# A change to a kernel

A Trainium2 kernel in raw Bass. Each change is traced through the code before it is run; then its result is given, and at the end why.

## The inputs

From the reference program:

~~~python
kernel_name = 'mk_audio_tower_d2_tok_audfeat768_r4_a84fa1'
~~~

The reference program's inputs, by name, type and shape:

~~~text
x: float32 [16, 256, 192]
L0_tok_w: float32 [192, 1]
L0_tok_b: float32 [1]
L0_attn_Wq: float32 [192, 192]
L0_attn_bq: float32 [192]
L0_attn_Wk: float32 [192, 192]
L0_attn_bk: float32 [192]
L0_attn_Wv: float32 [192, 192]
L0_attn_bv: float32 [192]
L0_attn_Wo: float32 [192, 192]
L0_attn_bo: float32 [192]
L0_attn_ws: float32 [16]
L0_attn_bs: float32 [1]
L0_ffn_W1: float32 [768, 192]
L0_ffn_b1: float32 [768]
L0_ffn_W2: float32 [192, 768]
L0_ffn_b2: float32 [192]
L0_ffn_s_gelu: float32 []
L0_ffn_s_out: float32 []
L1_attn_Wq: float32 [192, 192]
L1_attn_bq: float32 [192]
L1_attn_Wk: float32 [192, 192]
L1_attn_bk: float32 [192]
L1_attn_Wv: float32 [192, 192]
L1_attn_bv: float32 [192]
L1_attn_Wo: float32 [192, 192]
L1_attn_bo: float32 [192]
L1_ffn_W1: float32 [16, 192, 192]
L1_ffn_b1: float32 [16, 192]
L1_ffn_W2: float32 [16, 192, 192]
L1_ffn_b2: float32 [16, 192]
L1_ffn_Wg: float32 [16, 192]
L1_ffn_bg: float32 [16]
~~~

## The kernel

This version passes the check below. Parts that the changes do not touch are left out, as marked.

~~~python
from contextlib import ExitStack
import concourse.bass as bass
from concourse import mybir
F32 = mybir.dt.float32
BF16 = mybir.dt.bfloat16
I32 = mybir.dt.int32
U32 = mybir.dt.uint32
U8 = mybir.dt.uint8
ALU = mybir.AluOpType
ACT = mybir.ActivationFunctionType
AX = mybir.AxisListType
RMAX = bass.bass_isa.ReduceOp.max
B, N, D = 16, 256, 192
KEEP = int(round(N * 0.7))
TA = 128
TB = KEEP - TA
TILES = ((0, TA), (1, TB))
HEADS, HD = 12, 16
DA, DB = 128, D - 128
SLOTS = B + 2
ROWS = 2 * SLOTS
UA = KEEP
UB = (KEEP + 1) // 2
UNITS = UA + UB
UG = 16
GROUPS = -(-UNITS // UG)
BODY = 2 * GROUPS
DVE_UNITS = 10
CHUNK = 4
CHUNKS = -(-GROUPS // CHUNK)
PT_COLS = GROUPS * 128
VC = HD + 1
EPS = 1e-5
HID = 4 * D
HT = HID // 128
HW = HT * KEEP
C2 = 1.4426950408889634
ROUNDS = HEADS // 4
PAIRS = HEADS // 2
EXPERTS = 16
XT = (B * KEEP + EXPERTS * 127) // 128
MAGIC = 1.5 * 2.0 ** 23
def build(nc, I, out):
    ctx = ExitStack()
    with ctx:
        def sb(name, shape, dt=F32):
            return ctx.enter_context(nc.sbuf_tensor(name, shape, dt))
        def ps(name):
            return ctx.enter_context(nc.psum_tensor(name, [128, 512], F32))
        def sem(name):
            return ctx.enter_context(nc.semaphore(name))
        resid = sb("resid", [128, SLOTS, 2, D])
# ... lines 53 to 63 left out
        def carve(shape):
            size = 1
            for n in shape[1:]:
                size *= n
            a = shared[0:shape[0], carved[0]:carved[0] + size]
            carved[0] += size
            if len(shape) == 2:
                return a
            names = "abc"[:len(shape) - 1]
            dims = {c: n for c, n in zip(names[1:], shape[2:])}
            return a.rearrange(f"p ({' '.join(names)}) -> p {' '.join(names)}", **dims)
# ... lines 75 to 130 left out
        psum = ctx.enter_context(nc.psum_tensor("psum", [128, 8 * 512], F32))
        bank_k0, bank_k1, bank_s0, bank_s1, bank_pta, bank_ptb, bank_pre, bank_out = (
            psum[:, 512 * n:512 * n + 512] for n in range(8))
# ... lines 134 to 139 left out
        ctx1 = work[:, 2 * B * D + 16 * KEEP:2 * B * D + 19 * KEEP]
# ... lines 141 to 147 left out
        KE = 2 * B * EXPERTS
# ... lines 149 to 176 left out
        xs_dram = nc.dram_tensor("xs_dram", (XT * 128, D), F32, kind="Internal").ap()
        ys_dram = nc.dram_tensor("ys_dram", (XT * 128, D), F32, kind="Internal").ap()
# ... lines 179 to 194 left out
        xqT = [[sb(f"xqT{n}a", [DA, KEEP], BF16), sb(f"xqT{n}b", [DB, KEEP], BF16)] for n in range(2)]
# ... lines 196 to 203 left out
        scores_dram = nc.dram_tensor("scores_dram", (2 * B, 128), F32, kind="Internal").ap()
# ... lines 205 to 276 left out
        xqT_psum = sem("xqT_psum")
        xqT_ready = sem("xqT_ready")
        qkv_psum = sem("qkv_psum")
        qkv_out = sem("qkv_out")
# ... lines 281 to 287 left out
        pair_pt = sem("pair_pt")
        ctx1_psum = sem("ctx1_psum")
        ctx1_out = sem("ctx1_out")
# ... lines 291 to 293 left out
        proj1_psum = sem("proj1_psum")
        added1 = sem("added1")
# ... lines 296 to 321 left out
        def units(g):
            return min(UG, UNITS - g * UG)
        def parts(g, lo, hi):
            hi = min(hi, units(g))
            cut = min(max(UA - g * UG, lo), hi)
            return [(h, a, e) for h, a, e in ((0, lo, cut), (1, cut, hi)) if e > a]
        def sums(eng, dst, k, q, g, lo, hi):
            for h, a, e in parts(g, lo, hi):
                ins = eng.tensor_tensor(
                    dst[:, a * KEEP:e * KEEP].rearrange("p (u s) -> p u s", s=KEEP),
                    k[:, h * KEEP:(h + 1) * KEEP].unsqueeze(1).to_broadcast([128, e - a, KEEP]),
                    q[:, g * UG + a:g * UG + e].unsqueeze(2).to_broadcast([128, e - a, KEEP]), ALU.add)
            return ins
        def staged(eng, step, lags, count=B):
            ahead, behind = lags
            first = max(4, behind + behind % 2)
            last = count - ahead - (count - ahead) % 2
            for i in range(first):
                step(i, i % 2)
            with eng.Fori(first // 2, last // 2) as j:
                for par in range(2):
                    step(2 * j + par, par)
            for i in range(last, count + behind):
                step(i, i % 2)
        def real(b, count=B):
            return not isinstance(b, int) or 0 <= b < count
        def need(eng, sem, value):
            if not isinstance(value, int) or value > 0:
                eng.wait_ge(sem, value)
        @block.sync
        def _(sp):
# ... lines 353 to 386 left out
            sp.dma_start(wg[1][DB:DB + 1, :], I["L1_ffn_bg"].rearrange("(o d) -> o d", o=1)).then_inc(e_loaded, 16)
            sp.wait_ge(added1, 2 * B)
            for dst, wt, bias in ((ew1, "L1_ffn_W1T", "L1_ffn_b1"), (ew2, "L1_ffn_W2T", "L1_ffn_b2")):
                for r, (lo, hi) in enumerate(((0, DA), (DA, D))):
# ... lines 391 to 394 left out
            def expert_step(i, par):
                if real(i, XT):
                    need(sp, exT_psum, i - 1)
                    sp.dma_start(xs[par][:, :], xs_dram[bass.ds(128 * i, 128), :]).then_inc(xs_loaded[par], 16)
                if real(i - 4, XT):
                    sp.wait_ge(ey_ready, i - 3)
                    sp.dma_start(ys_dram[bass.ds(128 * (i - 4), 128), :], ey[par][:, :]).then_inc(ys_stored[par], 16)
            staged(sp, expert_step, (0, 4), XT)
            for b in range(B):
                sp.wait_ge(summed, b + 1)
                for t, rows in TILES:
                    sp.dma_start(out[b, t * TA:t * TA + rows, :], resid[0:rows, b + 1, t, :]).then_inc(stored, 16)
            sp.wait_ge(stored, 16 * 2 * B)
        @block.gpsimd
        def _(pool):
            step = [0]
            def chain(ins):
                step[0] += 1
                ins.then_inc(const_step, 1)
                pool.wait_ge(const_step, step[0])
# ... lines 415 to 445 left out
            def pool_sums(b, par, g):
                n = b * GROUPS + g
                if g == 0:
                    pool.wait_ge(q_ready, b + 1)
                    pool.wait_ge(k_ready, b + 1)
                pool.wait_ge(tanh_done, n + 1)
                sums(pool, args[(par * GROUPS + g) % 2], k_sb[par], q_cols[par], g, DVE_UNITS, UG).then_inc(args_pool, 1)
# ... lines 453 to 460 left out
            def chain1(ins):
                at[0] += 1
                ins.then_inc(w1_step, 1)
                pool.wait_ge(w1_step, at[0])
# ... lines 465 to 485 left out
            for t, rows in TILES:
                r = resid[0:rows, 1:B + 1, t, :]
                pool.tensor_tensor(r, r, bo1[0:rows, :].unsqueeze(1).to_broadcast([rows, B, D]), ALU.add).then_inc(bo_added, 1)
            pool.wait_ge(added1, 2 * B)
            pool.memset(lower[:, :], 1.0)
            pool.memset(ones[:, :], 1.0)
# ... lines 492 to 523 left out
        def _(act):
# ... lines 525 to 556 left out
            def exps(n, slot):
                act.wait_ge(smax_done, n + 1)
                act.wait_ge(turned, n + 1)
                act.activation(p_sb[slot][:, :], s_sb[slot][:, :], ACT.Exp, bias=s_min[slot][:, :],
                               scale=-1.0).then_inc(exp_done, 1)
# ... lines 562 to 577 left out
            def ffn_step(i, par):
                if real(i + 1):
# ... lines 580 to 582 left out
                    x = fx[1 - par]
                    act.activation(x[0][:, :], bank_pre[:, 0:KEEP], ACT.Copy)
                    act.activation(x[1][:, :], bank_pre[0:DB, KEEP:2 * KEEP], ACT.Copy).then_inc(f_xT_ready, 1)
                if real(i):
                    if not isinstance(i, int) or i >= 2:
# ... lines 588 to 595 left out
            ffn_step(-1, 1)
            staged(act, ffn_step, (1, 0))
            act.wait_ge(var_ready, 3)
            act.activation(std[:, :], var[:, :], ACT.Sqrt).then_inc(std_ready, 1)
            act.preload_act_table_set("exp_and_others")
            def attn1_step(b, par):
                for u in range(PAIRS):
                    n, slot = PAIRS * b + u, u % 2
                    m = n - 2
                    if real(m, PAIRS * B):
                        uu, pp = ((u - 2), par) if u >= 2 else (u - 2 + PAIRS, 1 - par)
                        act.wait_ge(pair_turned, m + 1)
                        cols = slice(2 * uu * KEEP, 2 * uu * KEEP + 2 * KEEP)
                        act.activation(pt1[pp][0][:, cols], bank_pt[0][:, 0:2 * KEEP], ACT.Copy)
                        act.activation(pt1[pp][1][0:TB, cols], bank_pt[1][0:TB, 0:2 * KEEP], ACT.Copy).then_inc(pair_pt, 1)
                    if real(n, PAIRS * B):
                        act.wait_ge(pair_neg, n + 1)
                        need(act, pair_clipped, n - 1)
                        for e in range(2):
                            for t in range(2):
                                c = 2 * e + t
                                ins = act.activation(y1[slot][:, c * KEEP:(c + 1) * KEEP], pair_banks[slot][:, e, t, :],
                                                     ACT.Identity, bias=pneg[slot][:, c:c + 1], scale=C2 * 2.0 ** 23)
                        ins.then_inc(pair_scaled, 1)
                    if u == 3 and real(b + 1):
                        k_out(b + 1, 1 - par)
            def k_out(c, par):
                act.wait_ge(qkv_psum, 4 * c + 2)
                for r in range(2):
                    ins = act.activation(k1[par][:, r, :], bank_pre[:, r * KEEP:(r + 1) * KEEP],
                                         ACT.Identity, bias=bqk1[1][:, r:r + 1], scale=x_scale[:, :])
                ins.then_inc(qkv_out, 1)
            act.wait_ge(x3_step, 2)
            k_out(0, 0)
            staged(act, attn1_step, (1, 1))
            act.wait_ge(var_ready, 4)
            act.activation(std[:, :], var[:, :], ACT.Sqrt).then_inc(std_ready, 1)
            act.preload_act_table(ACT.Gelu)
            act.wait_ge(e_consts, 4)
            def gate_step(i, par):
                act.wait_ge(gxT_psum, i + 1)
                need(act, gate_psum, i - 1)
                act.activation(gxT[par][0][:, :], bank_k[par][:, 0:KEEP], ACT.Copy)
                act.activation(gxT[par][1][0:DB, :], bank_k[par][0:DB, KEEP:2 * KEEP], ACT.Copy).then_inc(gxT_ready, 1)
            staged(act, gate_step, (0, 0))
            def expert_step(i, par):
                if real(i - 1, XT):
                    act.wait_ge(eh_psum, i)
                    need(act, ehT_psum, i - 2)
                    act.activation(eh[1 - par][:, :], bank_s[1 - par][:, 0:D], ACT.Gelu).then_inc(eh_ready, 1)
                if real(i - 3, XT):
                    act.wait_ge(ey_psum, i - 2)
                    if real(i - 5, XT):
                        act.wait_ge(ys_stored[1 - par], 8 * (i - 6 + par) + 16)
                    act.activation(ey[1 - par][:, :], out_banks[1 - par][:, 0:D], ACT.Copy).then_inc(ey_ready, 1)
            staged(act, expert_step, (0, 5), XT)
        @block.vector
        def _(dve):
            for part in (resid[:, 0, :, :], resid[:, SLOTS - 1, :, :], stats[:, :, :], mean[:, :], rstd[:, :],
                         q_cols[0][:, :], q_cols[1][:, :], v_sb[0][:, :, :, :], v_sb[1][:, :, :, :],
                         xT[1][DB:DB + 1, :], ctxT[1][DB:DB + 1, :],
# ... lines 657 to 662 left out
            for k in range(2 * B):
                ins = dve.tensor_tensor_reduce(x_prod[:, k, :], x_all[:, k, :], tok_w[:, :], 1.0, 0.0,
                                               ALU.mult, ALU.add, tok_score[:, k:k + 1])
            ins.then_inc(dots_done, 1)
            dve.wait_ge(dots_done, 1)
            dve.tensor_scalar(tok_score[:, :], tok_score[:, :], tok_b[:, :], None, ALU.add).then_inc(scores_ready, 1)
            dve.wait_ge(consts, 1)
            dve.tensor_scalar(ws_place[:, :, :], ws_place[:, :, :], ws_col[:, :], -1.0, ALU.mult, ALU.mult).then_inc(ws_ready, 1)
            dve.tensor_scalar(bs_neg[:, :], bs_neg[:, :], -1.0, None, ALU.mult).then_inc(ws_ready, 1)
            dve.wait_ge(ws_ready, 2)
            dve.wait_ge(scoresT_psum, 1)
            dve.tensor_copy(tok_rowsT[:, :], bank_out[0:2 * B, 0:128]).then_inc(scoresT_ready, 1)
            dve.wait_ge(rows_loaded, 16 * 4)
            with dve.Fori(0, B) as b:
                for t in range(2):
# ... lines 678 to 685 left out
                    dve.wait_ge(compared, 4 * b + 2 * t + 2)
            dve.tensor_tensor(rank[:, :], above[:, :], ties[:, :], ALU.add).then_inc(rank_ready, 1)
            dve.wait_ge(rank_ready, 1)
            with dve.Fori(0, B // 2) as i:
                for par in range(2):
# ... lines 691 to 695 left out
                    ins.then_inc(onehot_ready, 1)
            def tile_stats(slot):
                for t, rows in TILES:
                    ins = dve.bn_stats(stats[0:rows, 2 * slot + t, :], resid[0:rows, slot, t, :])
                return ins
            with dve.Fori(0, B) as b:
                dve.wait_ge(resid_ready, b + 3)
                tile_stats(b + 1).then_inc(stats_done, 1)
            steps = [0]
            def link(ins):
                steps[0] += 1
                ins.then_inc(ln_step, 1)
                dve.wait_ge(ln_step, steps[0])
            def finish_stats(n):
                mE, mO, vE, vO = (stats[:, :, c] for c in (1, 4, 2, 5))
                dve.tensor_tensor(mean[:, :], mE, mO, ALU.add)
                dve.tensor_tensor(diff[:, :], mE, mO, ALU.subtract)
                link(dve.tensor_tensor(var[:, :], vE, vO, ALU.add))
                dve.tensor_scalar(mean[:, :], mean[:, :], 0.5, None, ALU.mult)
                dve.tensor_scalar(var[:, :], var[:, :], 1.0 / D, EPS, ALU.mult, ALU.add)
                link(dve.scalar_tensor_tensor(diff[:, :], diff[:, :], 0.25, diff[:, :], ALU.mult, ALU.mult))
                dve.tensor_tensor(var[:, :], var[:, :], diff[:, :], ALU.add).then_inc(var_ready, 1)
                dve.wait_ge(std_ready, n)
                link(dve.reciprocal(rstd[:, :], std[:, :]))
                link(dve.tensor_tensor(newt[:, :], rstd[:, :], rstd[:, :], ALU.mult))
                link(dve.tensor_tensor(newt[:, :], newt[:, :], var[:, :], ALU.mult))
                link(dve.tensor_scalar(newt[:, :], newt[:, :], -0.5, 1.5, ALU.mult, ALU.add))
                link(dve.tensor_tensor(rstd[:, :], rstd[:, :], newt[:, :], ALU.mult))
            dve.wait_ge(stats_done, B)
            finish_stats(1)
            def normalise(slot):
                for t, rows in TILES:
                    k = 2 * slot + t
                    ins = dve.tensor_scalar(normed[0:rows, t, :], resid[0:rows, slot, t, :],
                                            mean[0:rows, bass.ds(k, 1)], rstd[0:rows, bass.ds(k, 1)],
                                            ALU.subtract, ALU.mult)
                return ins
            def pre_norm(c):
                normalise(c + 1).then_inc(normed_ready, 1)
            def pre_xT(c):
                dve.wait_ge(xT_psum, c + 1)
                dve.tensor_copy(xT[0][:, :], bank_pre[:, 0:KEEP])
                dve.tensor_copy(xT[1][0:DB, :], bank_pre[0:DB, KEEP:2 * KEEP]).then_inc(xT_ready, 1)
            def pre_qk(c, par):
                dve.wait_ge(q_psum, c + 1)
                q = q_cols[par]
                dve.tensor_copy(q[:, 0:UA], bank_pre[:, 0:KEEP])
                dve.tensor_copy(q[0:64, UA:UNITS], bank_pre[0:64, KEEP:2 * KEEP:2])
                dve.tensor_copy(q[64:128, UA:UNITS - 1], bank_pre[64:128, KEEP + 1:2 * KEEP:2]).then_inc(q_ready, 1)
                dve.wait_ge(k_psum, c + 1)
                dve.tensor_copy(k_sb[par][:, :], bank_k[par][:, 0:2 * KEEP]).then_inc(k_ready, 1)
            def pre_v(c, par):
                dve.wait_ge(v_psum, c + 1)
                for t, rows in TILES:
                    ins = dve.tensor_copy(v_sb[par][0:rows, t, :, 0:HD],
                                          bank_pre[0:rows, t * D:(t + 1) * D].rearrange("p (h d) -> p h d", d=HD))
                ins.then_inc(v_ready, 1)
            def turn_out(b, par, c):
                last = min(CHUNK * c + CHUNK, GROUPS) - 1
                cols = (last + 1 - CHUNK * c) * 128
                dve.wait_ge(turned, b * GROUPS + last + 5)
                dve.tensor_copy(pt[par][0][:, CHUNK * c * 128:CHUNK * c * 128 + cols], bank_pt[0][:, 0:cols])
                dve.tensor_copy(pt[par][1][0:TB, CHUNK * c * 128:CHUNK * c * 128 + cols],
                                bank_pt[1][0:TB, 0:cols]).then_inc(pt_ready, 1)
            def ctx_out(b):
                dve.wait_ge(ctx_psum, b + 1)
                for t, rows in TILES:
                    c = bank_out[0:rows, t * HEADS * VC:(t + 1) * HEADS * VC].rearrange("p (h v) -> p h v", v=VC)
                    ins = dve.reciprocal(inv_sum[0:rows, t, :], c[:, :, HD])
                ins.then_inc(ctx_inv, 1)
                dve.wait_ge(ctx_inv, b + 1)
                for t, rows in TILES:
                    c = bank_out[0:rows, t * HEADS * VC:(t + 1) * HEADS * VC].rearrange("p (h v) -> p h v", v=VC)
                    ins = dve.tensor_tensor(ctx_sb[0:rows, t, :].rearrange("p (h d) -> p h d", d=HD), c[:, :, 0:HD],
                                            inv_sum[0:rows, t, :].unsqueeze(2).to_broadcast([rows, HEADS, HD]), ALU.mult)
                ins.then_inc(ctx_ready, 1)
            def ctxT_out(b):
                dve.wait_ge(ctxT_psum, b + 1)
                dve.tensor_copy(ctxT[0][:, :], bank_out[:, 0:KEEP])
                dve.tensor_copy(ctxT[1][0:DB, :], bank_out[0:DB, KEEP:2 * KEEP]).then_inc(ctxT_ready, 1)
            def add_out(b):
                dve.wait_ge(proj_psum, b + 1)
                for t, rows in TILES:
                    ins = dve.tensor_tensor(resid[0:rows, b, t, :], resid[0:rows, b, t, :],
                                            bank_out[0:rows, t * D:(t + 1) * D], ALU.add)
                ins.then_inc(resid_added, 1)
                dve.wait_ge(resid_added, 2 * b + 1)
                tile_stats(b).then_inc(resid_added, 1)
            def dve_sums(b, par, g):
                n = b * GROUPS + g
                if g == 0:
                    dve.wait_ge(q_ready, b + 1)
                dve.wait_ge(tanh_done, n + 1)
                sums(dve, args[(par * GROUPS + g) % 2], bank_k[par], q_cols[par], g, 0, DVE_UNITS).then_inc(args_dve, 1)
            def smax(b, par, g):
                n = b * GROUPS + g
                slot = (par * GROUPS + g) % 2
                dve.wait_ge(scored, n + 1)
                dve.wait_ge(exp_done, n + 1)
                dve.tensor_scalar(s_sb[slot][:, :], bank_s[slot][:, 0:KEEP], bs_neg[:, :], None, ALU.add, ALU.min,
                                  accum_out=s_min[slot][:, :]).then_inc(smax_done, 1)
# ... lines 797 to 821 left out
            def wchain(ins):
                wlink[0] += 1
                ins.then_inc(w_step, 1)
                dve.wait_ge(w_step, wlink[0])
# ... lines 826 to 863 left out
            def ffn_norm(i, par):
                for t, rows in TILES:
                    k = 2 * (i + 1) + t
                    ins = dve.tensor_scalar(fnorm[par][0:rows, t, :], resid[0:rows, i + 1, t, :],
                                            mean[0:rows, bass.ds(k, 1)], rstd[0:rows, bass.ds(k, 1)],
                                            ALU.subtract, ALU.mult)
                ins.then_inc(f_normed, 1)
            def ffn_step(i, par):
# ... lines 872 to 874 left out
                if real(i - 2):
# ... lines 876 to 895 left out
                    dve.wait_ge(f_added, 2 * b + 1)
                    tile_stats(b + 1).then_inc(f_added, 1)
                if real(i - 1):
                    b = i - 1
# ... lines 900 to 902 left out
                    dve.wait_ge(quant_step, 2 * b + 1)
                    dve.tensor_scalar(g, g, 127.0, MAGIC, ALU.min, ALU.add).then_inc(quant_step, 1)
                    dve.wait_ge(quant_step, 2 * b + 2)
                    if not isinstance(b, int) or b >= 2:
# ... lines 907 to 915 left out
            with dve.Fori(0, B) as b:
                for t, rows in TILES:
                    k = 2 * (b + 1) + t
                    ins = dve.tensor_scalar(xn3[0:rows, bass.ds(k - 2, 1), :].rearrange("p o d -> p (o d)"),
                                            resid[0:rows, b + 1, t, :],
                                            mean[0:rows, bass.ds(k, 1)], rstd[0:rows, bass.ds(k, 1)],
                                            ALU.subtract, ALU.mult)
# ... lines 923 to 938 left out
                ins = dve.tensor_scalar(part, part, x_inv[0:rows, :], -128.0, ALU.mult, ALU.max)
            ins.then_inc(x3_step, 1)
            dve.wait_ge(x3_step, 3)
            for t, rows in TILES:
                part = xn3[0:rows, t::2, :]
                ins = dve.tensor_scalar(part, part, 127.0, MAGIC, ALU.min, ALU.add)
            ins.then_inc(x3_step, 1)
            dve.wait_ge(x3_step, 4)
            def xq_make(c, par):
                need(dve, xqT_psum, c - 1)
                for t, rows in TILES:
                    ins = dve.tensor_scalar(xq[par][0:rows, t, :],
                                            xn3[0:rows, bass.ds(2 * c + t, 1), :].rearrange("p o d -> p (o d)"),
                                            MAGIC, None, ALU.subtract)
                ins.then_inc(xq_ready, 1)
            def xqT_out(c, par):
                dve.wait_ge(xqT_psum, c + 1)
                b16 = bank_pre.bitcast(BF16)
                dve.tensor_copy(xqT[par][0][:, :], b16[:, 0:KEEP])
                dve.tensor_copy(xqT[par][1][:, :], b16[0:DB, 256:256 + KEEP]).then_inc(xqT_ready, 1)
            def q_out(c, par, fill):
                dve.wait_ge(qkv_psum, 4 * c + fill + 1)
                for col in range(2):
                    src = bank_pre[:, col * KEEP:(col + 1) * KEEP]
                    kind, r = (0, col) if fill == 0 else (col, 2)
                    dst = (q1 if kind == 0 else k1)[par][:, r, 0:KEEP]
                    ins = dve.tensor_scalar(dst, src, x_scale[:, :], bqk1[kind][:, r:r + 1], ALU.mult, ALU.add)
                ins.then_inc(qkv_out, 1)
            def v_out(c, par):
                dve.wait_ge(qkv_psum, 4 * c + 4)
                for t, rows in TILES:
                    ins = dve.scalar_tensor_tensor(
                        v1[par][0:rows, t, :, 0:HD],
                        bank_pre[0:rows, t * D:(t + 1) * D].rearrange("p (h d) -> p h d", d=HD), x_scale[0:rows, :],
                        bv1[0:rows, :].rearrange("p (h d) -> p h d", d=HD), ALU.mult, ALU.add)
                ins.then_inc(qkv_out, 1)
            def ctx1_part(b, lo, hi, k):
                dve.wait_ge(ctx1_psum, 2 * b + k + 1)
                dve.tensor_copy(ctx1[:, lo * KEEP:hi * KEEP], bank_out[:, 0:(hi - lo) * KEEP]).then_inc(ctx1_out, 1)
            def ctx1_divide(b, lo, hi, k):
                dve.wait_ge(sums_psum, 2 * b + k + 1)
                dve.reciprocal(inv1[:, lo * KEEP:hi * KEEP], bank_out[:, 0:(hi - lo) * KEEP]).then_inc(sums_inv, 1)
                dve.wait_ge(sums_inv, 2 * b + k + 1)
                dve.tensor_tensor(ctxn[:, lo * KEEP:hi * KEEP], ctx1[:, lo * KEEP:hi * KEEP],
                                  inv1[:, lo * KEEP:hi * KEEP], ALU.mult).then_inc(ctxn_ready, 1)
            def attn1_step(b, par):
                for u in range(PAIRS):
                    n, slot = PAIRS * b + u, u % 2
                    if real(n, PAIRS * B):
                        dve.wait_ge(pair_scored, n + 1)
                        need(dve, pair_scaled, n - 1)
                        dve.tensor_reduce(pmax[slot][:, :, :], pair_banks[slot], AX.X, ALU.max).then_inc(pair_maxed, 1)
                        dve.wait_ge(pair_maxed, n + 1)
                        dve.tensor_scalar(pneg[slot][:, :], pmax[slot][:, :, :].rearrange("p e t -> p (e t)"),
                                          -C2 * 2.0 ** 23, None, ALU.mult).then_inc(pair_neg, 1)
                    if real(n - 1, PAIRS * B):
                        other = p1[1 - slot].bitcast(I32)
                        dve.wait_ge(pair_scaled, n)
                        need(dve, pair_turned, n - 2)
                        dve.tensor_scalar(other, y1[1 - slot], -1.0, -126.0 * 2.0 ** 23, ALU.min, ALU.max).then_inc(pair_clipped, 1)
                        dve.wait_ge(pair_clipped, n)
                        dve.tensor_scalar(other, other, -(1 << 30), None, ALU.bitwise_xor).then_inc(pair_powered, 1)
                    if u == 0 and real(b - 1):
                        ctx1_part(b - 1, 0, 2, 0)
                    if u == 1 and real(b - 1):
                        ctx1_divide(b - 1, 0, 2, 0)
                    if u == 2 and real(b - 1):
                        ctx1_part(b - 1, 2, 3, 1)
                    if u == 3 and real(b - 1):
                        ctx1_divide(b - 1, 2, 3, 1)
                    if u == 4 and real(b - 1):
                        dve.wait_ge(proj1_psum, b)
                        for t, rows in TILES:
                            r = resid[0:rows, b, t, :]
                            ins = dve.tensor_tensor(r, r, bank_out[0:rows, t * D:(t + 1) * D], ALU.add)
                        ins.then_inc(added1, 1)
                        dve.wait_ge(added1, 2 * b - 1)
                        tile_stats(b).then_inc(added1, 1)
                    if not real(b + 1):
                        continue
                    if u == 0:
                        xq_make(b + 1, 1 - par)
                    if u == 1:
                        xqT_out(b + 1, 1 - par)
                    if u in (2, 4):
                        q_out(b + 1, 1 - par, u - 2)
                    if u == 5:
                        v_out(b + 1, 1 - par)
            xq_make(0, 0)
            xqT_out(0, 0)
            q_out(0, 0, 0)
            q_out(0, 0, 2)
            v_out(0, 0)
            dve.wait_ge(bo_added, 2)
            staged(dve, attn1_step, (1, 1))
            dve.wait_ge(added1, 2 * B)
            finish_stats(4)
            dve.wait_ge(e_consts, 4)
            logits, hot, work_a, work_b = gate
            dve.memset(logits, 0.0).then_inc(g_step, 1)
            dve.wait_ge(g_step, 1)
            def gate_step(i, par):
                if real(i):
                    for t, rows in TILES:
                        k = 2 * (i + 1) + t
                        ins = dve.tensor_scalar(xn4[0:rows, bass.ds(k - 2, 1), :].rearrange("p o d -> p (o d)"),
                                                resid[0:rows, i + 1, t, :],
                                                mean[0:rows, bass.ds(k, 1)], rstd[0:rows, bass.ds(k, 1)],
                                                ALU.subtract, ALU.mult)
                    ins.then_inc(n4_ready, 1)
                    dve.wait_ge(n4_ready, 2 * i + 1)
                    need(dve, gxT_psum, i - 1)
                    for t, rows in TILES:
                        ins = dve.tensor_copy(fnorm[par][0:rows, t, :],
                                              xn4[0:rows, bass.ds(2 * i + t, 1), :].rearrange("p o d -> p (o d)"))
                    ins.then_inc(n4_ready, 1)
                if real(i - 2):
# ... lines 1056 to 1059 left out
                    ins.then_inc(gate_out, 1)
            staged(dve, gate_step, (0, 2))
            gsteps = [1]
            def glink(ins):
                gsteps[0] += 1
                ins.then_inc(g_step, 1)
                dve.wait_ge(g_step, gsteps[0])
# ... lines 1067 to 1100 left out
            def expert_step(i, par):
                if real(i, XT):
                    dve.wait_ge(exT_psum, i + 1)
                    need(dve, eh_psum, i - 1)
                    dve.tensor_copy(exT[par][0][:, :], bank_k[par][:, 0:128])
                    dve.tensor_copy(exT[par][1][0:DB, :], bank_k[par][0:DB, 128:256]).then_inc(exT_ready, 1)
                if real(i - 2, XT):
                    dve.wait_ge(ehT_psum, i - 1)
                    need(dve, ey_psum, i - 3)
                    dve.tensor_copy(ehT[par][0][:, :], bank_pt[par][:, 0:128])
                    dve.tensor_copy(ehT[par][1][0:DB, :], bank_pt[par][0:DB, 128:256]).then_inc(ehT_ready, 1)
# ... lines 1112 to 1119 left out
        def _(pe):
            pe.wait_ge(scores_ready, 1)
            pe.wait_ge(consts, 1)
            pe.transpose(bank_out[0:2 * B, 0:128], tok_score[:, :], ident[:, :]).then_inc(scoresT_psum, 1)
            pe.sem_inc(picked, 2)
            with pe.Fori(0, B // 2) as i:
# ... lines 1126 to 1140 left out
            def turn_tokens(bank, src):
                for r, (lo, hi) in enumerate(((0, DA), (DA, D))):
                    for t, rows in TILES:
                        ins = pe.transpose(bank[0:hi - lo, r * KEEP + t * TA:r * KEEP + t * TA + rows],
                                           src[0:rows, t, lo:hi], ident[0:rows, 0:rows])
                return ins
            def product(out, lhs, rhs):
                pe.matmul(out, lhs[0], rhs[0], start=True, stop=False)
                return pe.matmul(out, lhs[1], rhs[1], start=False, stop=True)
            def pre_turn(c):
                pe.wait_ge(normed_ready, c + 1)
                if not isinstance(c, int):
                    pe.wait_ge(v_ready, c)
                turn_tokens(bank_pre, normed).then_inc(xT_psum, 1)
            def pre_qk_mm(c, par):
                pe.wait_ge(xT_ready, c + 1)
                x = (xT[0][:, :], xT[1][:, :])
                for h in range(2):
                    ins = product(bank_pre[:, h * KEEP:(h + 1) * KEEP], [w[:, 128 * h:128 * h + 128] for w in wq0], x)
                ins.then_inc(q_psum, 1)
                for h in range(2):
                    ins = product(bank_k[par][:, h * KEEP:(h + 1) * KEEP], [w[:, 128 * h:128 * h + 128] for w in wk0], x)
                ins.then_inc(k_psum, 1)
            def pre_v_mm(c):
                pe.wait_ge(q_ready, c + 1)
                for t, rows in TILES:
                    ins = product(bank_pre[0:rows, t * D:(t + 1) * D],
                                  [x[:, t * TA:t * TA + rows] for x in xT], [w[:, :] for w in wv0])
                ins.then_inc(v_psum, 1)
# ... lines 1170 to 1182 left out
            def turn_group(b, par, g):
                n = b * GROUPS + g
                pslot = (par * GROUPS + g - 3) % 2
                bb, gg = (b, g - 3) if g >= 3 else (b - 1, g - 3 + GROUPS)
                c, k = gg // CHUNK, gg % CHUNK
                pe.wait_ge(exp_done, n + 2)
                if k == 0:
                    pe.wait_ge(pt_ready, CHUNKS * bb + c + 2)
                pe.transpose(bank_pt[0][:, 128 * k:128 * k + 128], p_sb[pslot][:, 0:TA], ident[:, :])
                pe.transpose(bank_pt[1][0:TB, 128 * k:128 * k + 128], p_sb[pslot][:, TA:KEEP],
                             ident[:, :]).then_inc(turned, 1)
            def head_cols(h, t0, rows):
                first, step = (h, 8) if h < 8 else (8 * UA + h - 8, 4)
                return slice(first + step * t0, first + step * (t0 + rows - 1) + 1, step)
            def context(b, par, heads):
                for h in heads:
                    for t, rows in TILES:
                        o = bank_out[0:rows, t * HEADS * VC + h * VC:t * HEADS * VC + (h + 1) * VC]
                        for s, srows in TILES:
                            ins = pe.matmul(o, pt[1 - par][s][0:srows, head_cols(h, t * TA, rows)],
                                            v_sb[1 - par][0:srows, s, h, :], start=(s == 0), stop=(s == 1))
                return ins
            def lagging(b, par, g, last=False):
# ... lines 1206 to 1213 left out
                if g == 11:
                    pe.wait_ge(ctx_ready, b + 1)
                    turn_tokens(bank_out, ctx_sb).then_inc(ctxT_psum, 1)
                if g == 13:
                    pe.wait_ge(ctxT_ready, b + 1)
# ... lines 1219 to 1241 left out
            def ffn_step(i, par):
                if real(i + 1):
                    pe.wait_ge(f_normed, i + 2)
                    if not isinstance(i, int) or i >= 0:
                        pe.wait_ge(f_xT_ready, i + 1)
                    turn_tokens(bank_pre, fnorm[1 - par]).then_inc(f_xT_psum, 1)
                if real(i):
                    pe.wait_ge(f_xT_ready, i + 1)
# ... lines 1250 to 1269 left out
            def xq_turn(c, par):
                pe.wait_ge(xq_ready, c + 1)
                need(pe, qkv_out, 4 * c)
                b16 = bank_pre.bitcast(BF16)
                for r, (lo, hi) in enumerate(((0, DA), (DA, D))):
                    for t, rows in TILES:
                        ins = pe.transpose(b16[0:hi - lo, r * 256 + t * TA:r * 256 + t * TA + rows],
                                           xq[par][0:rows, t, lo:hi], ident16[0:rows, 0:rows])
                ins.then_inc(xqT_psum, 1)
            def split_product(pairs):
                out, terms = pairs
                for n, (lhs, rhs) in enumerate(terms):
                    ins = pe.matmul(out, lhs, rhs, start=(n == 0), stop=(n == len(terms) - 1))
                return ins
            def qkv_mm(c, par, fill):
                if fill == 0:
                    pe.wait_ge(xqT_ready, c + 1)
                else:
                    pe.wait_ge(qkv_out, 4 * c + fill)
                x = xqT[par]
                if fill < 3:
# ... lines 1291 to 1300 left out
                ins.then_inc(qkv_psum, 1)
            def context1(b, par, r, col):
                for s, srows in TILES:
                    for j in range(4):
                        h = 4 * r + j
                        ins = pe.matmul(bank_out[32 * j:32 * j + 32, col * KEEP:(col + 1) * KEEP],
                                        v1[par][0:srows, s, h, :], pt1[par][s][0:srows, h * KEEP:(h + 1) * KEEP],
                                        start=(s == 0), stop=(s == 1))
                return ins
            def spread_sums(b, lo, hi, k):
                pe.wait_ge(ctx1_out, 2 * b + k + 1)
                pe.matmul(bank_out[:, 0:(hi - lo) * KEEP], pick_sum[:, :], ctx1[:, lo * KEEP:hi * KEEP],
                          start=True, stop=True).then_inc(sums_psum, 1)
            def attn1_step(b, par):
                for u in range(PAIRS):
                    n, slot = PAIRS * b + u, u % 2
                    if real(n, PAIRS * B):
                        if u == 0:
                            pe.wait_ge(qkv_out, 4 * b + 3)
                        need(pe, pair_scaled, n - 1)
                        for t in range(2):
                            for e in range(2):
                                r, j = (2 * u + e) // 4, (2 * u + e) % 4
                                ins = pe.matmul(pair_banks[slot][:, e, t, :],
                                                q1[par][32 * j:32 * j + 32, r, t * TA:(t + 1) * TA],
                                                k1[par][32 * j:32 * j + 32, r, :], start=True, stop=True)
                        ins.then_inc(pair_scored, 1)
                    m = n - 2
                    if real(m, PAIRS * B):
                        pe.wait_ge(pair_powered, m + 1)
                        need(pe, pair_pt, m)
                        p = p1[slot].rearrange("p (e t s) -> p e t s", e=2, t=2)
                        for e in range(2):
                            for s, srows in TILES:
                                for t, rows in TILES:
                                    c = e * KEEP + t * TA
                                    ins = pe.transpose(bank_pt[s][0:srows, c:c + rows],
                                                       p[0:rows, e, t, s * TA:s * TA + srows], ident[0:rows, 0:rows])
                        ins.then_inc(pair_turned, 1)
                    if real(b - 1):
                        if u == 0:
                            pe.wait_ge(pair_pt, PAIRS * (b - 1) + 4)
                            context1(b - 1, 1 - par, 1, 1).then_inc(ctx1_psum, 1)
                        if u == 1:
                            spread_sums(b - 1, 0, 2, 0)
                        if u == 2:
                            pe.wait_ge(pair_pt, PAIRS * b)
                            pe.wait_ge(ctxn_ready, 2 * b - 1)
                            context1(b - 1, 1 - par, 2, 0).then_inc(ctx1_psum, 1)
                        if u == 3:
                            spread_sums(b - 1, 2, 3, 1)
                        if u == 4:
                            pe.wait_ge(ctxn_ready, 2 * b)
                            for t, rows in TILES:
                                for r in range(ROUNDS):
                                    ins = pe.matmul(bank_out[0:rows, t * D:(t + 1) * D],
                                                    ctxn[:, r * KEEP + t * TA:r * KEEP + t * TA + rows], wo1[:, r, :],
                                                    start=(r == 0), stop=(r == ROUNDS - 1))
                            ins.then_inc(proj1_psum, 1)
                    if u == 5 and real(b):
                        need(pe, added1, 2 * b)
                        pe.wait_ge(qkv_out, 4 * b + 4)
                        pe.wait_ge(pair_pt, PAIRS * b + 2)
                        context1(b, par, 0, 0)
                    if real(b + 1):
                        if u == 1:
                            xq_turn(b + 1, 1 - par)
                        if u >= 2:
                            qkv_mm(b + 1, 1 - par, u - 2)
            pe.wait_ge(w1_ready, 1)
            pe.wait_ge(w1_loaded, 16 * 20)
            xq_turn(0, 0)
            for fill in range(4):
                qkv_mm(0, 0, fill)
            staged(pe, attn1_step, (1, 1))
            pe.wait_ge(e_loaded, 16 * 9)
            def gate_step(i, par):
                if real(i):
                    pe.wait_ge(n4_ready, 2 * i + 2)
                    need(pe, gxT_ready, i - 1)
                    turn_tokens(bank_k[par], fnorm[par]).then_inc(gxT_psum, 1)
                if real(i - 1):
                    pe.wait_ge(gxT_ready, i)
                    need(pe, gate_out, i - 2)
                    for t, rows in TILES:
                        ins = product(bank_s[1 - par][0:rows, t * EXPERTS:(t + 1) * EXPERTS],
                                      [x[:, t * TA:t * TA + rows] for x in gxT[1 - par]], [w[:, :] for w in wg])
                    ins.then_inc(gate_psum, 1)
            staged(pe, gate_step, (0, 1))
            pe.wait_ge(chosen, 1)
            hot = gate[1].rearrange("p e k -> p (e k)")
            pe.matmul(bank_pt[0][:, 0:KE], lower[:, :], hot, start=True, stop=True)
            pe.matmul(bank_pt[1][:, 0:KE], ones[:, :], hot, start=True, stop=True).then_inc(prefix_psum, 1)
            def turn_tile(bank, src):
                pe.transpose(bank[:, 0:128], src[:, 0:DA], ident[:, :])
                return pe.transpose(bank[0:DB, 128:256], src[:, DA:D], ident[:, :])
            def expert_product(o, lhs, w, tile):
                e = pe.value_load(owner_i[0:1, bass.ds(tile, 1)], min_val=0, max_val=EXPERTS - 1)
                pe.matmul(o, lhs[0][:, :], w[0][:, bass.ds(e * D, D)], start=True, stop=False)
                return pe.matmul(o, lhs[1][:, :], w[1][:, bass.ds(e * D, D)], start=False, stop=True)
# ... lines 1401 to 1419 left out
_TURNED = ["L0_attn_Wq", "L0_attn_Wk", "L0_attn_Wv", "L0_attn_Wo", "L0_ffn_W1", "L0_ffn_W2",
           "L1_ffn_W1", "L1_ffn_W2", "L1_ffn_Wg"]
_COLS = {"L0_ffn_b1": 128, "L1_attn_bq": 4 * HD, "L1_attn_bk": 4 * HD}
_INS = ["x", "L0_tok_w", "L0_tok_b", "L0_attn_bq", "L0_attn_bk", "L0_attn_bv", "L0_attn_bo", "L0_attn_ws", "L0_attn_bs",
# ... lines 1424 to 1426 left out
def kernel(**inputs):
# ... lines 1428 to 1433 left out
    for name in _INS + _TURNED + list(_COLS):
# ... lines 1435 to 1443 left out
        aps[name] = nc.dram_tensor(f"in_{name}", a.shape, _mybir.dt.from_np(a.dtype), kind="ExternalInput").ap()
    out = nc.dram_tensor("out", (B, KEEP, D), F32, kind="ExternalOutput").ap()
# ... lines 1446 to 1449 left out
~~~

## The check

Each version is built for the chip and then run in the instruction-level simulator with its race detector on. The run must end, and the outputs must be finite and agree with the reference within bounds. A version can fail by a data race, a semaphore race, a deadlock, NaN or inf, wrong values, a read of memory that it has not written, or a refusal by the build. The simulator fills memory that was never written with NaN and refuses most reads of bytes that still belong to an earlier tile.

## Change 1, to the kernel above

~~~diff
--- before.py
+++ after.py
@@ -617,8 +617,22 @@
                                 ins = act.activation(y1[slot][:, c * KEEP:(c + 1) * KEEP], pair_banks[slot][:, e, t, :],
                                                      ACT.Identity, bias=pneg[slot][:, c:c + 1], scale=C2 * 2.0 ** 23)
                         ins.then_inc(pair_scaled, 1)
+                    if u == 0 and real(b - 1):
+                        ctx1_part(b - 1, 0, 2, 0)
+                    if u == 3 and real(b - 1):
+                        ctx1_part(b - 1, 2, 3, 1)
+                    if u == 1 and real(b + 1):
+                        xqT_out(b + 1, 1 - par)
                     if u == 3 and real(b + 1):
                         k_out(b + 1, 1 - par)
+            def ctx1_part(b, lo, hi, k):
+                act.wait_ge(ctx1_psum, 2 * b + k + 1)
+                act.activation(ctx1[:, lo * KEEP:hi * KEEP], bank_out[:, 0:(hi - lo) * KEEP], ACT.Copy).then_inc(ctx1_out, 1)
+            def xqT_out(c, par):
+                act.wait_ge(xqT_psum, c + 1)
+                b16 = bank_pre.bitcast(BF16)
+                act.activation(xqT[par][0][:, :], b16[:, 0:KEEP], ACT.Copy)
+                act.activation(xqT[par][1][:, :], b16[0:DB, 256:256 + KEEP], ACT.Copy).then_inc(xqT_ready, 1)
             def k_out(c, par):
                 act.wait_ge(qkv_psum, 4 * c + 2)
                 for r in range(2):
@@ -626,6 +640,7 @@
                                          ACT.Identity, bias=bqk1[1][:, r:r + 1], scale=x_scale[:, :])
                 ins.then_inc(qkv_out, 1)
             act.wait_ge(x3_step, 2)
+            xqT_out(0, 0)
             k_out(0, 0)
             staged(act, attn1_step, (1, 1))
             act.wait_ge(var_ready, 4)
@@ -951,11 +966,6 @@
                                             xn3[0:rows, bass.ds(2 * c + t, 1), :].rearrange("p o d -> p (o d)"),
                                             MAGIC, None, ALU.subtract)
                 ins.then_inc(xq_ready, 1)
-            def xqT_out(c, par):
-                dve.wait_ge(xqT_psum, c + 1)
-                b16 = bank_pre.bitcast(BF16)
-                dve.tensor_copy(xqT[par][0][:, :], b16[:, 0:KEEP])
-                dve.tensor_copy(xqT[par][1][:, :], b16[0:DB, 256:256 + KEEP]).then_inc(xqT_ready, 1)
             def q_out(c, par, fill):
                 dve.wait_ge(qkv_psum, 4 * c + fill + 1)
                 for col in range(2):
@@ -972,9 +982,6 @@
                         bank_pre[0:rows, t * D:(t + 1) * D].rearrange("p (h d) -> p h d", d=HD), x_scale[0:rows, :],
                         bv1[0:rows, :].rearrange("p (h d) -> p h d", d=HD), ALU.mult, ALU.add)
                 ins.then_inc(qkv_out, 1)
-            def ctx1_part(b, lo, hi, k):
-                dve.wait_ge(ctx1_psum, 2 * b + k + 1)
-                dve.tensor_copy(ctx1[:, lo * KEEP:hi * KEEP], bank_out[:, 0:(hi - lo) * KEEP]).then_inc(ctx1_out, 1)
             def ctx1_divide(b, lo, hi, k):
                 dve.wait_ge(sums_psum, 2 * b + k + 1)
                 dve.reciprocal(inv1[:, lo * KEEP:hi * KEEP], bank_out[:, 0:(hi - lo) * KEEP]).then_inc(sums_inv, 1)
@@ -984,6 +991,12 @@
             def attn1_step(b, par):
                 for u in range(PAIRS):
                     n, slot = PAIRS * b + u, u % 2
+                    if u == 0 and real(b - 2):
+                        dve.wait_ge(proj1_psum, b - 1)
+                        for t, rows in TILES:
+                            r = resid[0:rows, b - 1, t, :]
+                            ins = dve.tensor_tensor(r, r, bank_out[0:rows, t * D:(t + 1) * D], ALU.add)
+                        ins.then_inc(added1, 1)
                     if real(n, PAIRS * B):
                         dve.wait_ge(pair_scored, n + 1)
                         need(dve, pair_scaled, n - 1)
@@ -998,39 +1011,27 @@
                         dve.tensor_scalar(other, y1[1 - slot], -1.0, -126.0 * 2.0 ** 23, ALU.min, ALU.max).then_inc(pair_clipped, 1)
                         dve.wait_ge(pair_clipped, n)
                         dve.tensor_scalar(other, other, -(1 << 30), None, ALU.bitwise_xor).then_inc(pair_powered, 1)
-                    if u == 0 and real(b - 1):
-                        ctx1_part(b - 1, 0, 2, 0)
                     if u == 1 and real(b - 1):
                         ctx1_divide(b - 1, 0, 2, 0)
-                    if u == 2 and real(b - 1):
-                        ctx1_part(b - 1, 2, 3, 1)
-                    if u == 3 and real(b - 1):
+                    if u == 4 and real(b - 1):
                         ctx1_divide(b - 1, 2, 3, 1)
-                    if u == 4 and real(b - 1):
-                        dve.wait_ge(proj1_psum, b)
-                        for t, rows in TILES:
-                            r = resid[0:rows, b, t, :]
-                            ins = dve.tensor_tensor(r, r, bank_out[0:rows, t * D:(t + 1) * D], ALU.add)
-                        ins.then_inc(added1, 1)
-                        dve.wait_ge(added1, 2 * b - 1)
-                        tile_stats(b).then_inc(added1, 1)
+                    if u == 1 and real(b - 2):
+                        dve.wait_ge(added1, 2 * b - 3)
+                        tile_stats(b - 1).then_inc(added1, 1)
                     if not real(b + 1):
                         continue
                     if u == 0:
                         xq_make(b + 1, 1 - par)
-                    if u == 1:
-                        xqT_out(b + 1, 1 - par)
                     if u in (2, 4):
                         q_out(b + 1, 1 - par, u - 2)
                     if u == 5:
                         v_out(b + 1, 1 - par)
             xq_make(0, 0)
-            xqT_out(0, 0)
             q_out(0, 0, 0)
             q_out(0, 0, 2)
             v_out(0, 0)
             dve.wait_ge(bo_added, 2)
-            staged(dve, attn1_step, (1, 1))
+            staged(dve, attn1_step, (1, 2))
             dve.wait_ge(added1, 2 * B)
             finish_stats(4)
             dve.wait_ge(e_consts, 4)
@@ -1339,17 +1340,20 @@
                         ins.then_inc(pair_turned, 1)
                     if real(b - 1):
                         if u == 0:
+                            need(pe, added1, 2 * (b - 1))
                             pe.wait_ge(pair_pt, PAIRS * (b - 1) + 4)
+                            pe.wait_ge(qkv_out, 4 * b)
+                            context1(b - 1, 1 - par, 0, 0)
                             context1(b - 1, 1 - par, 1, 1).then_inc(ctx1_psum, 1)
                         if u == 1:
                             spread_sums(b - 1, 0, 2, 0)
-                        if u == 2:
+                        if u == 3:
                             pe.wait_ge(pair_pt, PAIRS * b)
                             pe.wait_ge(ctxn_ready, 2 * b - 1)
                             context1(b - 1, 1 - par, 2, 0).then_inc(ctx1_psum, 1)
-                        if u == 3:
+                        if u == 4:
                             spread_sums(b - 1, 2, 3, 1)
-                        if u == 4:
+                        if u == 5:
                             pe.wait_ge(ctxn_ready, 2 * b)
                             for t, rows in TILES:
                                 for r in range(ROUNDS):
@@ -1357,11 +1361,6 @@
                                                     ctxn[:, r * KEEP + t * TA:r * KEEP + t * TA + rows], wo1[:, r, :],
                                                     start=(r == 0), stop=(r == ROUNDS - 1))
                             ins.then_inc(proj1_psum, 1)
-                    if u == 5 and real(b):
-                        need(pe, added1, 2 * b)
-                        pe.wait_ge(qkv_out, 4 * b + 4)
-                        pe.wait_ge(pair_pt, PAIRS * b + 2)
-                        context1(b, par, 0, 0)
                     if real(b + 1):
                         if u == 1:
                             xq_turn(b + 1, 1 - par)
~~~

### Trace

1. Diff hunks in order.
- ACT `attn1_step`: adds `ctx1_part(b - 1, 0, 2, 0)` at u=0, `ctx1_part(b - 1, 2, 3, 1)` at u=3, `xqT_out(b + 1, 1 - par)` at u=1. Touches `bank_out`, `ctx1`, `ctx1_psum`, `ctx1_out`, `bank_pre`, `xqT`, `xqT_psum`, `xqT_ready`.
- ACT prologue: `xqT_out(0, 0)` before `k_out(0, 0)`.
- DVE: both helper definitions removed.
- DVE u=0: residual add of batch b-2 (slot b-1), waits `proj1_psum`, increments `added1`.
- DVE: parts removed; second divide moves from u=3 to u=4; stats of slot b-1 run at u=1; lag becomes `(1, 2)`.
- PE u=0: `need(pe, added1, 2 * (b - 1))`, `qkv_out` wait, and round 0 context moved here from u=5. Round 2 moves u=2→3, second spread 3→4, projection 4→5.

2. ACT operands. `xqT_out` reads PSUM viewed as BF16 and writes BF16 SBUF. The Trainium skill (PSUM page) allows ScalarE to read any dtype at element-aligned addresses; offset 256 of BF16 is aligned. `ctx1_part` reads F32 PSUM columns 0:358 and writes SBUF. Both destinations are SBUF, so the narrow PSUM write rule is not touched. Closed.

3. Does moving `xqT_out` leave `bank_pre` or `xqT` unordered? PE `xq_turn` increments `xqT_psum`; ACT waits `xqT_psum >= c + 1`, and fill 0 waits `xqT_ready >= c + 1` before overwriting the bank (the body of `qkv_mm` is partly left out, but that wait is printed). The previous readers of `xqT[par]` are PE matmuls for c-2, issued before `xq_turn(c)`; matmuls complete in program order. DVE `q_out` reads the bank only after `qkv_psum`, which follows `xqT_ready`. So ACT and DVE do not meet in the bank. Closed by those waits.

4. Is `ctx1` safe between ACT and DVE? DVE reads columns 0:2*KEEP of `ctx1` in its first divide and increments `ctxn_ready` to 2b-1. PE waits for that value at u=3 and for 2b at u=5, before the next batch's `ctx1_psum` that lets ACT overwrite. In the other direction, DVE's read follows `sums_psum`, which PE issues after `ctx1_out`. Closed in both directions.

5. Context inputs at PE u=0. Batch b-1 rounds 0 and 1 need pairs 0 to 3: `pair_pt >= 6(b-1)+4`. `v1` needs the fourth drain: `qkv_out >= 4b = 4(b-1)+4`. Round 2 at u=3 waits `pair_pt >= 6b`. The next write to `v1[1 - par]` is `v_out(b+1)` at DVE u=5, which needs `qkv_psum` 4(b+1)+4, issued by PE after round 2. Closed.

6. Step b=1 by hand. PE u=0: `need(added1, 0)` emits no wait; contexts run, `ctx1_psum` = 1. ACT u=0: waits 1, `ctx1_out` = 1. PE u=1: spread, `sums_psum` = 1, then `xq_turn(2)`. DVE u=1: divide, `ctxn_ready` = 1. ACT u=1: `xqT_out(2)`. DVE has fill 0 out at u=2. PE u=3: waits `ctxn_ready` 1, `ctx1_psum` = 2, then fill 1. ACT u=3: `ctx1_out` = 2, then `k_out`. PE u=4: spread, `sums_psum` = 2. DVE u=4: divide, `ctxn_ready` = 2. PE u=5: waits 2, `proj1_psum` = 1. Step 1 completes. DVE has done no residual add, since `real(b - 2)` is false at b=1; `added1` is 0.

7. Step b=2, PE u=0. PE waits `pair_scaled >= 11`, issues the scores of n=12, so `pair_scored` = 13. It transposes m=10 after `pair_powered >= 11`. Then `need(pe, added1, 2 * (b - 1))` becomes `added1 >= 2`. Who supplies the two increments?

8. Step b=2, DVE. u=0 first waits `proj1_psum >= 1`, met in step 6. It adds into slot 1: `added1` = 1. It then takes `pair_scored >= 13`, makes the max and negation, and processes n-1=11 after `pair_scaled >= 12`; `xq_make(3)` needs `xqT_psum >= 2`, met. At u=1 the order in the code is the `real(n, PAIRS * B)` block first, with n=13: `dve.wait_ge(pair_scored, n + 1)`, i.e. 14. Only after that and after `ctx1_divide(1, 0, 2, 0)` (which waits `sums_psum >= 3`) does `tile_stats(b - 1).then_inc(added1, 1)` bring `added1` to 2.

9. Can `pair_scored` reach 14 otherwise? Its fourteenth increment is the u=1 score group of PE step 2, after the u=0 block in PE's instruction stream. PE is held at `added1 >= 2`. `sums_psum` 3 is likewise issued at PE u=1. The PE reorder window only pulls LDWEIGHTS ahead, so no later score matmul passes the wait. ACT can run n=12 but supplies neither semaphore.

10. Could another increment of `added1` exist? SP, GpSimd and DVE all wait for exactly `2 * B`, and the two DVE increments per batch over 16 batches make 32. The add and stats self-wait `added1 >= 2 * b - 3` equals 1 at b=2, the first increment. The left-out expert and FFN lines come in other phases; nothing printed suggests a further one, and PE's wait stands at a point where DVE has issued only one.

11. The step is a Python-unrolled one: `first = max(4, 2) = 4` for lag 2 on DVE and `max(4, 1 + 1) = 4` on PE, so i=2 has literal integers and no loop shift hides the cycle. The last trips, i=14 to 17 on DVE and 14 to 16 on PE, do add every batch: i=17 handles batch 15. That count is right but is never reached.

12. Race before the cycle? Up to b=2, `bank_out` is written by PE projection, then read by DVE after `proj1_psum >= 1`; PE does not overwrite because it is held. `resid` slot 1 is guarded by `bo_added >= 2`. Nothing unordered appears earlier.

13. Weighing: PE waits for `added1` 2, whose second increment sits in DVE behind `pair_scored` 14, which PE issues only after that wait. The cycle is certain on every schedule, at the third batch, while the ACT moves are ordered. The forecast is a hang.

Verdict before the run: it deadlocks (chance of passing: 3 in 100).

### Result

The version deadlocked.

~~~text
DeadlockException: Deadlock detected!
simulate(): machine quiescent with 20 timeline(s) still parked — deadlock:
  core 0 I-1420: parked on SemWait { wait: SyncWait { sync_type: semaphore, id: 184, ant_name: Some("ctx1_psum"), wait_mode: sem_ge_imm, wait_value: Some(3), wait_reg: None }, receive_overhead_ns: 8 }
  core 0 I-3420: parked on SemWait { wait: SyncWait { sync_type: semaphore, id: 176, ant_name: Some("pair_scored"), wait_mode: sem_ge_imm, wait_value: Some(14), wait_reg: None }, receive_overhead_ns: 11 }
  core 0 I-496: parked on SemWait { wait: SyncWait { sync_type: semaphore, id: 190, ant_name: Some("added1"), wait_mode: sem_ge_imm, wait_value: Some(32), wait_reg: None }, receive_overhead_ns: 35 }
[cut]
~~~

## Trying a fix

Steps 7 to 9 found it: `pair_scored` 14 is DVE's wait, `ctx1_psum` 3 ACT's; `added1` 32 is a final waiter's, PE's line being cut. The moved context needs only `bank_out` read, count `2 * b - 3`; waiting also for stats closes the cycle.

~~~diff
--- before.py
+++ after.py
@@ -1341,5 +1341,5 @@
                     if real(b - 1):
                         if u == 0:
-                            need(pe, added1, 2 * (b - 1))
+                            need(pe, added1, 2 * b - 3)
                             pe.wait_ge(pair_pt, PAIRS * (b - 1) + 4)
                             pe.wait_ge(qkv_out, 4 * b)
~~~

At b=2 PE needs one increment, given by the residual add at the head of DVE's u=0, which waits only for the earlier projection. That add is the last reader of `bank_out`; the statistics read `resid`. The uncounted statistics increment follows DVE's own wait for the same count, so it is ordered. At b=16 the count is 29, again the add's. Remaining risk is a later fault that the deadlock hid; the other printed waits appear acyclic. Chance of passing: 88 in 100.

The patched version passed the check.

The pass confirms that the deadlock is gone and that no second fault showed in the simulator; the patched version was not run on a chip. The patch cures the fault: PE still waits for the last DVE read of the projection in `bank_out`, and no longer for the statistics. It gives up no part of the change.

## Why change 1 failed

The deciding rule is the debugging page's in the Trainium skill: an unsatisfiable set of semaphore waits hangs, and a chip would hang here too (not run). Before the change, DVE ran the add and the statistics together at u=4, and PE asked for both increments only at u=5, so that wait did not depend on work that PE had yet to issue.

The trace in hindsight. Steps 7 to 9 decided it and hold. Step 10 leans partly on left-out lines for the claim of no further `added1` increment; the deadlock fits it. The trace did not name ACT's park, a consequence of PE's. The pass of the patched version supports steps 2 to 5 in the simulator only.

To carry over. When a producer's second increment moves to a later sub-step than its first, recount every wait on that semaphore: no increment that a wait asks for may lie behind work that the waiting engine issues after the wait. A wait that only guards the reuse of a buffer needs no more than the increment that frees it; a wait for the later result still needs both.
